# A change to a kernel

A Trainium2 kernel in raw Bass. Each change is traced through the code before it is run; then its result is given, and at the end why.

## The inputs

The reference program's inputs, by name, type and shape:

~~~text
x: float32 [16, 256, 256]
ctx_1024: float32 [16, 256, 256]
g_xattn: float32 [1]
g_ffn: float32 [1]
L0_xattn_W_kv: float32 [512, 256]
L0_xattn_b_kv: float32 [512]
L0_xattn_W_out: float32 [256, 256]
L0_xattn_b_out: float32 [256]
L0_ffn_gate_w: float32 [8, 256]
L0_ffn_w1: float32 [8, 256, 1024]
L0_ffn_w2: float32 [8, 1024, 256]
~~~

## The kernel

This version passes the check below. Parts that the changes do not touch are left out, as marked.

~~~python
from contextlib import ExitStack
import concourse.bass as bass
from concourse import mybir
def flamingo_gated_block_kernel(nc, x, ctx_in, g_xattn, g_ffn, W_kv, b_kv, W_out, b_out, gate_w, w1, w2, out):
    fp32 = mybir.dt.float32
    bf16 = mybir.dt.bfloat16
    f32r = mybir.dt.float32r
    ALU = mybir.AluOpType
    ACT = mybir.ActivationFunctionType
    AX = mybir.AxisListType
    B, T, D = x.shape
    E, _, F = w1.shape
    P = 128
    H = 16
    DK = D // H
    CAP = 2 * T // E
    G = 4
    BG = B // G
    J = T // P
    TG = BG * J
    DC = D // P
    FC = F // P
    EP = E // 2
    HV = 11
    HP = H - HV
    NR = TG + 2
    EPS = 1e-5
    assert 2 * CAP == P and TG == E and BG == 4
    x_t = x.rearrange("b (j p) c -> (b j) p c", p=P)
    c_t = ctx_in.rearrange("b (j p) c -> (b j) p c", p=P)
    o_t = out.rearrange("b (j p) c -> (b j) p c", p=P)
    x2_d = nc.dram_tensor("x2_scratch", [B * J, P, D], fp32).ap()
    Q = 4
    FQ = F // Q
    w1_q = w1.rearrange("e (c p) (q f) -> e q p c f", p=P, q=Q)
    w1x_d = nc.dram_tensor("w1_parts", [E * Q, P, 2, DC, FQ], fp32).ap()
    w2_d = w2.rearrange("e (f p) d -> e p f d", p=P)
    es = ExitStack()
    with es:
        def sb(name, shape, dt=fp32):
            return es.enter_context(nc.sbuf_tensor(name, shape, dt))
        def sb_overlaid(first, second):
            with nc.sbuf_tensor(*first) as one:
                pass
            return one, sb(*second)
        def sem(name):
            return es.enter_context(nc.semaphore(name))
        def sems(name, k):
            return [sem(f"{name}{i}") for i in range(k)]
# ... lines 50 to 58 left out
        woT = sb("woT", [P, DC, D])
        gwT = sb("gwT", [P, DC, E])
        bias_b = sb("bias_b", [3, 3 * D], bf16)
        xt = sb("xt", [P, 4, D])
        ct = sb("ct", [P, 2, D])
        ctT = sb("ctT", [P, DC, P])
        q = sb("q", [P, 2, D])
        kvs = sb("kvs", [P, 2, 2 * D])
        prod_v = sb("prod_v", [P, HV * DK * DK])
        prod_p = sb("prod_p", [P, HP * DK * DK])
        wrow = prod_v[:, 0:6 * D].rearrange("p (a c) -> p a c", c=D)
        bias_row = prod_v[0:1, 6 * D:9 * D]
        gwrow = prod_v[0:E, 9 * D:10 * D]
        bias_pc = prod_p[0:1, :].bitcast(bf16)[:, 0:9 * D].rearrange("o (k n) -> o k n", k=3)
        tree_a = sb("tree_a", [P, HP * DK * 8])
        tree_b = sb("tree_b", [P, HP * DK * 4])
        tree_c = sb("tree_c", [P, HP * DK * 2])
        S = sb("S", [P, H * DK])
        Sc = sb("Sc", [P, H * DK])
        mx = sb("mx", [P, H])
        Ex = sb("Ex", [P, H * DK])
        den = sb("den", [P, H])
        rden = sb("rden", [P, H])
        co = sb("co", [P, D])
# ... lines 83 to 93 left out
        xnT = sb("xnT", [P, DC, P])
        lg = sb("lg", [P, J, BG, E])
# ... lines 96 to 99 left out
        grec = sb("grec", [P, J * BG])
        pr = sb("pr", [P, J, BG, E])
        work, mask, cum = (prod_v[0:BG * E, T * k:T * (k + 1)] for k in range(3))
        top8 = sb("top8", [BG * E, 8])
        spare = sb("spare", [P, 1])
        posm = sb("posm", [P, T])
        posT = sb("posT", [P, J, BG, E])
        Sel, hT = sb_overlaid(("Sel", [P, BG, J, E, CAP], f32r), ("hT", [P, 2, FC, BG * CAP], fp32))
        Gs = sb("Gs", [P, 2, J, E, CAP])
        xin = sb("xin", [P, 2, DC, E, BG, CAP], f32r)
        GT = sb("GT", [P, BG, EP, T])
        w1in, w1s = sb_overlaid(("w1in", [P, Q, 2, DC, FQ], fp32), ("w1s", [P, Q, 2, DC, FQ], f32r))
        w2s = sb("w2s", [P, 2, FC, D])
        ys = sb("ys", [P, 2, 2, D])
        Y = sb("Y", [P, BG, EP, D])
        w1raw = Y
        xr = sb("xr", [P, 4, D])
        bank = [es.enter_context(nc.psum_tensor(f"bank{i}", [P, 512], fp32)) for i in range(8)]
        KV, S0, S1, HB, YB = bank[0:2], bank[2], bank[3], bank[4:6], bank[6:8]
        CB = HB + YB
        setup_loaded, setup_b, gates_tanh = sem("setup_loaded"), sem("setup_b"), sem("gates_tanh")
        ident_ready, consts_ready = sem("ident_ready"), sem("consts_ready")
        setup_t, setup_ev = sem("setup_t"), sem("setup_ev")
        bias_rows, bias_step, bias_moved = sem("bias_rows"), sem("bias_step"), sem("bias_moved")
        mv_set, grec_ready = sem("mv_set"), sem("grec_ready")
        x_loaded, c_loaded = sems("x_loaded", 4), sems("c_loaded", 2)
        ctT_psum, ctT_ready, kv_psum, kvs_ready = sem("ctT_psum"), sem("ctT_ready"), sem("kv_psum"), sem("kvs_ready")
# ... lines 127 to 129 left out
        prodv_s, prodp_s, tree_s = sem("prodv_s"), sem("prodp_s"), sem("tree_s")
        Sv_done, Sp_done, mx_done, Sc_ready, E_ready, den_done, rden_done = (
            sem("Sv_done"), sem("Sp_done"), sem("mx_done"), sem("Sc_ready"), sem("E_ready"), sem("den_done"), sem("rden_done"))
        cov_done, cop_done, con_ready = sem("cov_done"), sem("cop_done"), sem("con_ready")
        coT_psum, coT_ready, wo_psum, x2_ready, x2_stored = (
            sem("coT_psum"), sem("coT_ready"), sem("wo_psum"), sem("x2_ready"), sems("x2_stored", 2))
        xnT_psum, xnT_ready, lg_psum, lg_ready = sem("xnT_psum"), sem("xnT_ready"), sem("lg_psum"), sem("lg_ready")
        gstep, gexp_ready, pr_ready, prT_psum, work_ready, found8, removed8, mask_ready, cum_ready, posm_ready = (
            sem("gstep"), sem("gexp_ready"), sem("pr_ready"), sem("prT_psum"), sem("work_ready"), sem("found8"),
            sem("removed8"), sem("mask_ready"), sem("cum_ready"), sem("posm_ready"))
        posT_psum, posT_ready, sel_ready, gs_ready = sem("posT_psum"), sem("posT_ready"), sem("sel_ready"), sem("gs_ready")
        gt_psum, gt_ready, xin_psum, xin_ready = sem("gt_psum"), sem("gt_ready"), sem("xin_psum"), sem("xin_ready")
        w1_loaded, w2_loaded = sems("w1_loaded", Q), sems("w2_loaded", 2)
        raw_loaded, high_made, low_psum, low_made, parts_stored = (
            sems("raw_loaded", Q), sem("high_made"), sem("low_psum"), sem("low_made"), sems("parts_stored", Q))
        minus_ready, w1_ready = sem("minus_ready"), sem("w1_ready")
        h_psum, h_ready, y_psum, y_ready = sem("h_psum"), sem("h_ready"), sem("y_psum"), sem("y_ready")
        y_moved = [sems("y_moved_even", 2), sems("y_moved_odd", 2)]
        comb_psum, fin_ready = sem("comb_psum"), sem("fin_ready")
        xr_loaded, out_stored = sems("xr_loaded", 4), sems("out_stored", 4)
        out_done = sem("out_done")
        block = es.enter_context(nc.Block())
        @block.sync
        def _(sp):
            def load_x(g, i):
                t = g * TG + i
                if not (isinstance(g, int) and g == 0 and i < 4):
                    sp.wait_ge(x2_ready, t - 3)
                sp.dma_start(xt[:, i % 4, :], x_t[bass.ds(t, 1)].rearrange("o p c -> p (o c)")).then_inc(x_loaded[i % 4], 16)
            def load_c(g, i):
                t = g * TG + i
                if not (isinstance(g, int) and g == 0 and i < 2):
                    sp.wait_ge(ctT_psum, t - 1)
                sp.dma_start(ct[:, i % 2, :], c_t[bass.ds(t, 1)].rearrange("o p c -> p (o c)")).then_inc(c_loaded[i % 2], 16)
            def store_x2(g, i, known=False):
                t = g * TG + i
                if not known:
                    sp.wait_ge(x2_ready, t + 1)
                sp.dma_start(x2_d[bass.ds(t, 1)].rearrange("o p c -> p (o c)"), x2[:, i % 2, :]).then_inc(x2_stored[i % 2], 16)
            def load_w1(g, e, k):
                if not (isinstance(g, int) and g == 0 and e == 0):
                    sp.wait_ge(h_psum, Q * (g * E + e - 1) + k + 1)
                sp.dma_start(w1in[:, k], w1x_d[Q * (e % E) + k]).then_inc(w1_loaded[k], 16)
            def load_raw(e, k):
                if e > 0:
                    sp.wait_ge(low_psum, Q * (e - 1) + k + 1)
                sp.dma_start(w1raw[:, k, 0:DC, :], w1_q[e, k]).then_inc(raw_loaded[k], 16)
            def store_parts(e, k):
                sp.wait_ge(low_made, Q * e + k + 1)
                sp.dma_start(w1x_d[Q * e + k], w1s[:, k].bitcast(fp32)).then_inc(parts_stored[k], 16)
            def load_w2(g, e):
                if not (isinstance(g, int) and g == 0 and e < 2):
                    sp.wait_ge(y_psum, 2 * (g * E + e - 1))
                sp.dma_start(w2s[:, e % 2, :, :], w2_d[e % E]).then_inc(w2_loaded[e % 2], 16)
            def move_y(g, e):
                n = g * E + e
                sp.wait_ge(y_ready, 2 * n + 2)
                for beta in range(2):
                    rows = slice(CAP * (e % 2), CAP * (e % 2) + CAP)
                    sp.dma_start(Y[rows, beta:BG:2, e // 2, :], ys[CAP * beta:CAP * beta + CAP, e % 2, :, :]).then_inc(y_moved[e % 2][beta], 16)
            def finish(g):
                for i in range(TG):
# ... lines 192 to 204 left out
            def store_out(g, i):
                t = g * TG + i
                sp.wait_ge(fin_ready, t + 1)
                sp.dma_start(o_t[bass.ds(t, 1)].rearrange("o p c -> p (o c)"), xr[:, i % 4, :]).then_inc(out_stored[i] if i < 4 else out_done, 16)
            sp.dma_start(ct[:, 0, :], c_t[0]).then_inc(c_loaded[0], 16)
            for a in range(DC):
# ... lines 211 to 214 left out
            sp.dma_start(gwrow[:, :], gate_w).then_inc(setup_loaded, 16)
            sp.dma_start(gates[:, 0:1], g_xattn.rearrange("(a n) -> a n", a=1).broadcast_to([P, 1])).then_inc(setup_b, 16)
            sp.dma_start(gates[:, 1:2], g_ffn.rearrange("(a n) -> a n", a=1).broadcast_to([P, 1])).then_inc(setup_b, 16)
            sp.dma_start(con[0:1, 0:D], b_kv.rearrange("(o a n) -> o a n", o=1, a=2)[:, 0, :]).then_inc(setup_b, 16)
            sp.dma_start(co[0:1, 0:D], b_kv.rearrange("(o a n) -> o a n", o=1, a=2)[:, 1, :]).then_inc(setup_b, 16)
            sp.dma_start(bias_row[0:1, 2 * D:3 * D], b_out.rearrange("(o n) -> o n", o=1)).then_inc(setup_b, 16)
            sp.dma_start(xt[:, 0, :], x_t[0]).then_inc(x_loaded[0], 16)
# ... lines 222 to 231 left out
            def slot_loads(g, i):
                if i + 3 < TG:
                    load_x(g, i + 3)
                if i + 2 < TG:
                    load_c(g, i + 2)
# ... lines 237 to 273 left out
            move_y(G - 1, E - 1)
            finish(G - 1)
            for stored in x2_stored:
                sp.wait_ge(stored, 16 * B * J // 2)
        @block.gpsimd
        def _(pool):
            def share(in0, in1, dst, n_tree, done):
                pv = prod_p[:, :].rearrange("p (h a b) -> p h a b", a=DK, b=DK)
                pool.tensor_tensor(pv, in0, in1, ALU.mult).then_inc(prodp_s, 1)
                pool.wait_ge(prodp_s, n_tree + 1)
                src = prod_p[:, :].rearrange("p (r b) -> p r b", b=DK)
                for k, buf in enumerate((tree_a, tree_b, tree_c)):
                    w = DK >> (k + 1)
                    nxt = buf[:, :].rearrange("p (r b) -> p r b", b=w)
                    pool.tensor_tensor(nxt, src[:, :, 0:w], src[:, :, w:2 * w], ALU.add).then_inc(tree_s, 1)
                    pool.wait_ge(tree_s, 3 * n_tree + k + 1)
                    src = nxt
                pool.tensor_tensor(dst.rearrange("p (r b) -> p r b", b=1), src[:, :, 0:1], src[:, :, 1:2], ALU.add).then_inc(done, 1)
            def rsqrt(n):
                pool.wait_ge(ve_ready, n + 1)
                pool.tensor_tensor(rs[:, :], ve[:, :], neg_half[:, :], ALU.pow).then_inc(rs_ready, 1)
            def tile_of(g, i):
                t = g * TG + i
                qi = q[:, i % 2, :].rearrange("p (h d) -> p h d", d=DK)[:, HV:H, :]
                Kv = kvs[:, i % 2, 0:D].rearrange("p (t d) -> p t d", d=DK)
                Vv = kvs[:, i % 2, D:2 * D].rearrange("p (d t) -> p d t", t=DK)
                Ev = Ex[:, :].rearrange("p (h t) -> p h t", t=DK)[:, HV:H, :]
                full = [P, HP, DK, DK]
                pool.wait_ge(q_ready, t + 1)
                pool.wait_ge(kvs_ready, t + 1)
                if not (isinstance(g, int) and g == 0 and i == 0):
                    pool.wait_ge(Sc_ready, t)
                share(Kv.unsqueeze(1).broadcast_to(full), qi.unsqueeze(2).broadcast_to(full),
                      S[:, HV * DK:H * DK], 2 * t, Sp_done)
                rsqrt(NR * g + i + 1)
                pool.wait_ge(E_ready, t + 1)
                if not (isinstance(g, int) and g == 0 and i == 0):
                    pool.wait_ge(con_ready, t)
                share(Vv.unsqueeze(1).broadcast_to(full), Ev.unsqueeze(2).broadcast_to(full),
                      co[:, HV * DK:H * DK], 2 * t + 1, cop_done)
            def attention(g):
                for i in range(TG):
                    tile_of(g, i)
                rsqrt(NR * g + TG + 1)
            def gated_selection(g):
                for b in range(BG):
                    n = g * BG + b
                    pool.wait_ge(sel_ready, n + 1)
                    if b >= 2:
                        pool.wait_ge(gt_psum, J * (n - 1))
                    for j in range(J):
                        ins = pool.tensor_tensor(Gs[:, b % 2, j], Sel[:, b, j].bitcast(fp32), pr[:, j, b, :].unsqueeze(2).broadcast_to([P, E, CAP]), ALU.mult)
                    ins.then_inc(gs_ready, 1)
            pool.iota(iota1[:, :], pattern=[[1, CAP]], base=1, channel_multiplier=0,
                      allow_small_or_imprecise_dtypes=True).then_inc(consts_ready, 1)
            pool.memset(neg_half[:, :], -0.5).then_inc(consts_ready, 1)
            pool.memset(ident[:, :], 0.0).then_inc(ident_ready, 1)
            pool.wait_ge(ident_ready, 1)
            pool.affine_select(out=ident[:, :], in_=ident[:, :], compare_op=ALU.not_equal, fill=1.0,
                               base=0, pattern=[[-1, P]], channel_multiplier=1).then_inc(ident_ready, 1)
            pool.wait_ge(ident_ready, 2)
            pool.tensor_scalar(minus_ident[:, :], ident[:, :], -1.0, None, ALU.mult).then_inc(minus_ready, 1)
            pool.wait_ge(consts_ready, 2)
            rsqrt(0)
            attention(0)
# ... lines 339 to 344 left out
        def _(dve):
            def first(g, i=0):
                return isinstance(g, int) and g == 0 and i == 0
            def wait_apart(sem, value):
                dve.wait_ge(sem, value)
                dve.memset(spare[:, :], 0.0)
            def products(in0, in1, dst, n, done):
                pv = prod_v[:, :].rearrange("p (h a b) -> p h a b", a=DK, b=DK)
                dve.tensor_tensor(pv, in0, in1, ALU.mult).then_inc(prodv_s, 1)
                dve.wait_ge(prodv_s, n + 1)
                dve.tensor_reduce(dst, prod_v[:, :].rearrange("p (r b) -> p r b", b=DK), axis=AX.X, op=ALU.add).then_inc(done, 1)
            def stats(g, i_x, i_x2):
                if i_x is not None:
                    t = g * TG + i_x
                    dve.wait_ge(x_loaded[i_x % 4], 16 * (g * (TG // 4) + i_x // 4) + 16)
                    dve.bn_stats(st1[:, :], xt[:, i_x % 4, :]).then_inc(st_x, 1)
                    wait_apart(st_x, t + 1)
                    dve.bn_aggr(mv[:, 0, :], st1[:, :]).then_inc(mv_ready, 1)
                if i_x2 is not None:
                    t = g * TG + i_x2
                    dve.wait_ge(x2_ready, t + 1)
                    dve.bn_stats(st2[:, :], x2[:, i_x2 % 2, :]).then_inc(st_x2, 1)
                    wait_apart(st_x2, t + 1)
                    dve.bn_aggr(mv[:, 1, :], st2[:, :]).then_inc(mv_ready, 1)
                done = (TG if i_x is None else i_x + 1) + (0 if i_x2 is None else i_x2 + 1)
                dve.wait_ge(mv_ready, 2 * TG * g + done)
                dve.tensor_scalar(ve[:, :], mv[:, :, 1], EPS, None, ALU.add).then_inc(ve_ready, 1)
            def make_q(g, i):
                dve.tensor_scalar(q[:, i % 2, :], xt[:, i % 4, :], mv[:, 0, 0:1], rs[:, 0:1], ALU.subtract, ALU.mult).then_inc(q_ready, 1)
            def make_xn(g, i):
                if i == 0:
                    dve.wait_ge(xin_psum, 2 * DC * BG * g)
                dve.tensor_scalar(xn[:, i % 2, :], x2[:, i % 2, :], mv[:, 1, 0:1], rs[:, 1:2], ALU.subtract, ALU.mult).then_inc(xn_ready, 1)
            def split_xn(g, i):
                dve.wait_ge(xnh_ready, g * TG + i + 1)
                dve.tensor_tensor(xnl[:, i, :], xn[:, i % 2, :], xnh[:, i, :].bitcast(fp32), ALU.subtract).then_inc(xnl_ready, 1)
            def residual(g, i):
                t = g * TG + i
                dve.wait_ge(wo_psum, t + 1)
                if not (isinstance(g, int) and g == 0 and i < 2):
                    dve.wait_ge(x2_stored[i % 2], 16 * (g * (TG // 2) + i // 2))
                dve.scalar_tensor_tensor(x2[:, i % 2, :], S0[:, 0:D], tanh_g[:, 0:1], xt[:, i % 4, :],
                                         ALU.mult, ALU.add).then_inc(x2_ready, 1)
            def tile_of(g, i):
                t = g * TG + i
                full = [P, HV, DK, DK]
                kvp = KV[i % 2]
                Kp = kvp[:, 0:D].rearrange("p (t d) -> p t d", d=DK)
                Vp = kvp[:, D:2 * D].rearrange("p (d t) -> p d t", t=DK)
                qi = q[:, i % 2, :].rearrange("p (h d) -> p h d", d=DK)[:, 0:HV, :]
                Ev = Ex[:, :].rearrange("p (h t) -> p h t", t=DK)
                dve.wait_ge(kvs_ready, t + 1)
                dve.wait_ge(q_ready, t + 1)
                products(Kp.unsqueeze(1).broadcast_to(full), qi.unsqueeze(2).broadcast_to(full), S[:, 0:HV * DK], 2 * t, Sv_done)
                if i > 0:
                    residual(g, i - 1)
                stats(g, i + 1 if i + 1 < TG else None, i - 1 if i > 0 else None)
                dve.wait_ge(Sp_done, t + 1)
                dve.wait_ge(Sv_done, t + 1)
                Sv = S[:, :].rearrange("p (h t) -> p h t", t=DK)
                dve.reduce_max(mx[:, :], Sv, AX.X).then_inc(mx_done, 1)
                dve.wait_ge(mx_done, t + 1)
                if not first(g, i):
                    dve.wait_ge(E_ready, t)
                dve.tensor_tensor(Sc[:, :].rearrange("p (h t) -> p h t", t=DK), Sv,
                                  mx[:, :].unsqueeze(2).broadcast_to([P, H, DK]), ALU.subtract).then_inc(Sc_ready, 1)
                dve.wait_ge(rs_ready, NR * g + i + 2)
                if i + 1 < TG:
                    if not (isinstance(g, int) and g == 0 and i == 0):
                        dve.wait_ge(cop_done, t)
                    make_q(g, i + 1)
                if i > 0:
                    make_xn(g, i - 1)
                dve.wait_ge(E_ready, t + 1)
                dve.tensor_reduce(den[:, :], Ev, axis=AX.X, op=ALU.add).then_inc(den_done, 1)
                products(Vp.unsqueeze(1).broadcast_to(full), Ev[:, 0:HV, :].unsqueeze(2).broadcast_to(full), co[:, 0:HV * DK], 2 * t + 1, cov_done)
                if i > 0:
                    split_xn(g, i - 1)
                dve.wait_ge(den_done, t + 1)
                dve.reciprocal(rden[:, :], den[:, :]).then_inc(rden_done, 1)
                dve.wait_ge(rden_done, t + 1)
                dve.wait_ge(cop_done, t + 1)
                dve.wait_ge(cov_done, t + 1)
                if not first(g, i):
                    dve.wait_ge(coT_psum, t)
                dve.tensor_tensor(con[:, :].rearrange("p (h d) -> p h d", d=DK), co[:, :].rearrange("p (h d) -> p h d", d=DK),
                                  rden[:, :].unsqueeze(2).broadcast_to([P, H, DK]), ALU.mult).then_inc(con_ready, 1)
            def first_q(g):
                dve.wait_ge(rs_ready, NR * g + 1)
                make_q(g, 0)
            def end_attention(g):
                residual(g, TG - 1)
                stats(g, None, TG - 1)
                dve.wait_ge(rs_ready, NR * g + NR)
                make_xn(g, TG - 1)
                split_xn(g, TG - 1)
            def gate_softmax(g):
                v8 = lambda m: m[:, :, :, :].rearrange("p j b e -> p (j b) e")
                bc = lambda m: m[:, :].unsqueeze(2).broadcast_to([P, J * BG, E])
                dve.wait_ge(lg_ready, TG * g + TG)
                dve.reduce_max(gmx[:, :], v8(lg), AX.X).then_inc(gstep, 1)
                dve.wait_ge(gstep, 3 * g + 1)
                dve.tensor_tensor(v8(lgs), v8(lg), bc(gmx), ALU.subtract).then_inc(gstep, 1)
                dve.wait_ge(gexp_ready, g + 1)
                dve.reduce_sum(gsum[:, :], v8(pe_), AX.X).then_inc(gstep, 1)
                dve.wait_ge(gstep, 3 * g + 3)
                dve.reciprocal(grec[:, :], gsum[:, :]).then_inc(grec_ready, 1)
                dve.wait_ge(grec_ready, g + 1)
                dve.tensor_tensor(v8(pr), v8(pe_), bc(grec), ALU.mult).then_inc(pr_ready, 1)
            def choose_tokens(g, gl):
                dve.wait_ge(prT_psum, g + 1)
                dve.tensor_copy(work[:, :], S1[0:BG * E, 0:T]).then_inc(work_ready, 1)
                wait_apart(work_ready, g + 1)
                for r in range(CAP // 8):
# ... lines 459 to 466 left out
                dve.wait_ge(mask_ready, g + 1)
                dve.tensor_tensor_scan(cum[:, :], ones_f[0:BG * E, :], mask[:, :], 0.0, ALU.mult, ALU.add).then_inc(cum_ready, 1)
                dve.wait_ge(cum_ready, g + 1)
                dve.tensor_tensor(posm[0:BG * E, :], cum[:, :], mask[:, :], ALU.mult).then_inc(posm_ready, 1)
                if gl is not None:
                    last_sum(gl, TG - 1)
            def last_sum(g, i):
                dve.wait_ge(comb_psum, g * TG + i + 1)
                dve.wait_ge(xr_loaded[i % 4], 16 * (g * (TG // 4) + i // 4) + 16)
                dve.scalar_tensor_tensor(xr[:, i % 4, :], CB[i % 4][:, 0:D], tanh_g[:, 1:2], xr[:, i % 4, :],
                                         ALU.mult, ALU.add).then_inc(fin_ready, 1)
            def selection(g):
                dve.wait_ge(posT_psum, g + 1)
                dve.tensor_copy(posT[:, :, :, :].rearrange("p j b e -> p j (b e)"),
                                S0[:, 0:T].rearrange("p (j n) -> p j n", j=J)[:, :, 0:BG * E]).then_inc(posT_ready, 1)
                dve.wait_ge(posT_ready, g + 1)
                for b in range(BG):
                    for j in range(J):
                        ins = dve.tensor_tensor(Sel[:, b, j], iota1[:, :].unsqueeze(1).broadcast_to([P, E, CAP]),
                                                posT[:, j, b, :].unsqueeze(2).broadcast_to([P, E, CAP]), ALU.is_equal)
                    ins.then_inc(sel_ready, 1)
            dve.memset(ones_f[:, :], 1.0).then_inc(consts_ready, 1)
            dve.memset(ones_b[:, :], 1.0).then_inc(consts_ready, 1)
            dve.memset(posm[:, :], 0.0).then_inc(consts_ready, 1)
            dve.wait_ge(setup_b, 5 * 16)
            for half, row in enumerate((con, co)):
                src = row[0:1, 0:D].rearrange("o (t d two) -> o two t d", d=DK, two=2)
                hk = H // 2
                dve.tensor_copy(bias_row[0:1, D // 2 * half:D // 2 * (half + 1)].rearrange("o (t d) -> o t d", d=DK), src[:, 0])
                dve.tensor_copy(bias_row[0:1, D:2 * D].rearrange("o (d t) -> o t d", t=H)[:, hk * half:hk * (half + 1), :], src[:, 1]).then_inc(bias_rows, 1)
            dve.wait_ge(bias_rows, 2)
            for k in range(3):
# ... lines 499 to 503 left out
            for c in range(DC):
# ... lines 505 to 507 left out
                dve.tensor_copy(wkvT[:, c, D:2 * D].rearrange("p (d t) -> p t d", t=H),
                                src[:, D:2 * D].rearrange("p (t d) -> p t d", d=DK)).then_inc(setup_ev, 1)
                dve.wait_ge(setup_t, 2 * c + 2)
                src = bank[5 + 2 * c]
                dve.tensor_copy(woT[:, c, :], src[:, 0:D])
                dve.tensor_copy(gwT[:, c, :], src[:, D:D + E]).then_inc(setup_ev, 1)
            dve.memset(mv[:, 1, :], 1.0).then_inc(mv_set, 1)
            dve.wait_ge(mv_set, 1)
# ... lines 516 to 536 left out
        def _(act):
            def copy(dst, src, done):
                act.activation(dst, src, ACT.Copy).then_inc(done, 1)
            def take_ctT(g, i):
                act.wait_ge(ctT_psum, g * TG + i + 1)
                copy(ctT[:, :, :].rearrange("p c t -> p (c t)"), S0[:, 0:D], ctT_ready)
            def take_kv(g, i):
                t = g * TG + i
                act.wait_ge(kv_psum, t + 1)
                if not (isinstance(g, int) and g == 0 and i < 2):
                    act.wait_ge(cop_done, t - 1)
                copy(kvs[:, i % 2, :], KV[i % 2][:, :], kvs_ready)
            def exponentials(g, i):
                t = g * TG + i
                act.wait_ge(Sc_ready, t + 1)
                if not (isinstance(g, int) and g == 0 and i == 0):
                    act.wait_ge(cov_done, t)
                    act.wait_ge(cop_done, t)
                act.activation(Ex[:, :], Sc[:, :], ACT.Exp, scale=DK ** -0.5).then_inc(E_ready, 1)
            def take_coT(g, i):
                act.wait_ge(coT_psum, g * TG + i + 1)
                copy(coT[:, :, :].rearrange("p c t -> p (c t)"), S1[:, 0:D], coT_ready)
            def round_xn(g, i):
                act.wait_ge(xn_ready, g * TG + i + 1)
                copy(xnh[:, i, :], xn[:, i % 2, :], xnh_ready)
            def take_xnT(g, i):
                act.wait_ge(xnT_psum, g * TG + i + 1)
                copy(xnT[:, :, :].rearrange("p c t -> p (c t)"), S1[:, 0:D], xnT_ready)
            def take_logits(g, i):
                act.wait_ge(lg_psum, g * TG + i + 1)
                copy(lg[:, i % J, i // J, :], S0[:, 0:E], lg_ready)
            def gelu(g, e, k):
                act.wait_ge(h_psum, Q * (g * E + e) + k + 1)
                if e < 2 and k == 0:
                    act.wait_ge(gs_ready, BG * g + 2 * (e + 1))
                act.activation(hT[:, e % 2, 2 * k:2 * k + 2, :].rearrange("p f n -> p (f n)"), HB[k % 2][:, :], ACT.Gelu).then_inc(h_ready, 1)
            def take_y(g, e, pair):
                n = g * E + e
                act.wait_ge(y_psum, 2 * n + pair + 1)
                if e >= 2:
                    for beta in range(2):
                        act.wait_ge(y_moved[e % 2][beta], 16 * (g * (E // 2) + e // 2))
                copy(ys[:, e % 2, pair, :], YB[pair][:, 0:D], y_ready)
            def take_xin(g, b):
                for m in range(2 * DC):
                    act.wait_ge(xin_psum, 2 * DC * (g * BG + b) + m + 1)
                    copy(xin[:, m // DC, m % DC, :, b, :], HB[m % 2][:, :].rearrange("p (e s) -> p e s", e=E), xin_ready)
            def type_w1(g, e, k):
                n = g * E + e
                act.wait_ge(w1_loaded[k], 16 * (n + 1))
                copy(w1s[:, k], w1in[:, k], w1_ready)
            def make_high(e, k):
                act.wait_ge(raw_loaded[k], 16 * (e + 1))
                if e > 0:
                    act.wait_ge(parts_stored[k], 16 * e)
                copy(w1s[:, k, 0], w1raw[:, k, 0:DC, :], high_made)
            def take_low(e, k):
                act.wait_ge(low_psum, Q * e + k + 1)
                copy(w1s[:, k, 1], CB[k][:, :].rearrange("p (c f) -> p c f", c=DC), low_made)
            def split_w1(e, ks):
                for k in ks:
                    make_high(e, k)
                for k in ks:
                    take_low(e, k)
            def take_GT(g, b):
                for j in range(J):
                    act.wait_ge(gt_psum, J * (g * BG + b) + j + 1)
                    copy(GT[:, b, :, P * j:P * (j + 1)], YB[j][:, :].rearrange("p (e t) -> p e t", e=EP), gt_ready)
            def begin_experts(g):
                for b in range(BG):
                    take_xin(g, b)
                    if b > 0:
                        take_GT(g, b - 1)
            def gate_exp(g):
                act.wait_ge(gstep, 3 * g + 2)
                act.activation(pe_[:, :, :, :].rearrange("p j b e -> p (j b e)"),
                               lgs[:, :, :, :].rearrange("p j b e -> p (j b e)"), ACT.Exp).then_inc(gexp_ready, 1)
# ... lines 614 to 664 left out
            def first_loads(g):
                for i in range(2):
                    act.dma_start(ct[:, i, :], c_t[bass.ds(g * TG + i, 1)].rearrange("o p c -> p (o c)")).then_inc(c_loaded[i], 16)
                for i in range(3):
                    act.dma_start(xt[:, i, :], x_t[bass.ds(g * TG + i, 1)].rearrange("o p c -> p (o c)")).then_inc(x_loaded[i], 16)
# ... lines 670 to 685 left out
        def _(pe):
            def transposes(dst, src, n):
                for c in range(n):
                    ins = pe.transpose(dst[:, P * c:P * (c + 1)], src[:, P * c:P * (c + 1)], ident[:, :])
                return ins
            def ctx_transposes(g, i):
                t = g * TG + i
                pe.wait_ge(c_loaded[i % 2], 16 * (g * (TG // 2) + i // 2) + 16)
                if i == 1 and not isinstance(g, int):
                    pe.wait_ge(posT_ready, g)
                elif i >= 3:
                    pe.wait_ge(lg_ready, t - 2)
                transposes(S0, ct[:, i % 2, :], DC).then_inc(ctT_psum, 1)
            def project_kv(g, i):
                t = g * TG + i
                pe.wait_ge(ctT_ready, t + 1)
                if not (isinstance(g, int) and g == 0 and i < 2):
                    pe.wait_ge(cov_done, t - 1)
                for c in range(DC):
                    pe.matmul(KV[i % 2][:, :], ctT[:, c, :], wkvT[:, c, :], start=(c == 0), stop=False)
                pe.matmul(KV[i % 2][:, :], ones_b[:, :], bias_b[:, 0:2 * D], start=False, stop=True).then_inc(kv_psum, 1)
            def co_transposes(g, i):
                t = g * TG + i
                pe.wait_ge(con_ready, t + 1)
                if i == 0 and not isinstance(g, int):
                    pe.wait_ge(work_ready, g)
                transposes(S1, con[:, :], DC).then_inc(coT_psum, 1)
            def project_out(g, i):
                pe.wait_ge(coT_ready, g * TG + i + 1)
                for c in range(DC):
                    pe.matmul(S0[:, 0:D], coT[:, c, :], woT[:, c, :], start=(c == 0), stop=False)
                pe.matmul(S0[:, 0:D], ones_b[:, :], bias_b[:, 2 * D:3 * D], start=False, stop=True).then_inc(wo_psum, 1)
            def xn_transposes(g, i):
                pe.wait_ge(xn_ready, g * TG + i + 1)
                transposes(S1, xn[:, i % 2, :], DC).then_inc(xnT_psum, 1)
            def logits(g, i):
                pe.wait_ge(xnT_ready, g * TG + i + 1)
                for c in range(DC):
                    ins = pe.matmul(S0[:, 0:E], xnT[:, c, :], gwT[:, c, :], start=(c == 0), stop=(c == DC - 1))
                ins.then_inc(lg_psum, 1)
            def hidden(g, e, k):
                n = g * E + e
                pe.wait_ge(w1_ready, Q * n + k + 1)
                if e == 0 and k < 2:
                    pe.wait_ge(xin_ready, 2 * DC * BG * (g + 1))
                else:
                    pe.wait_ge(h_ready, 4 * n + k - 1)
                terms = [(c, w, x_) for c in range(DC) for w, x_ in ((0, 0), (0, 1), (1, 0))]
                for f in range(2):
                    for m, (c, w, x_) in enumerate(terms):
                        ins = pe.matmul(HB[k % 2][:, D * f:D * (f + 1)], w1s[:, k, w, c, P * f:P * (f + 1)],
                                        xin[:, x_, c, e, :, :].rearrange("p b s -> p (b s)"), start=(m == 0), stop=(m == len(terms) - 1))
                ins.then_inc(h_psum, 1)
            def outputs(g, e, pair):
                n = g * E + e
# ... lines 741 to 747 left out
                for f in range(FC):
                    ins = pe.matmul(YB[pair][:, 0:D], hT[:, e % 2, f, P * pair:P * (pair + 1)], w2s[:, e % 2, f, :],
                                    start=(f == 0), stop=(f == FC - 1))
                ins.then_inc(y_psum, 1)
            def gather(g, b):
                n = g * BG + b
                pe.wait_ge(sel_ready, n + 1)
                for m in range(2 * DC):
                    if b > 0 or m >= 2:
                        pe.wait_ge(xin_ready, 2 * DC * n + m - 1)
                    part, c = (xnh, xnl)[m // DC], m % DC
                    for j in range(J):
                        ins = pe.matmul(HB[m % 2][:, :], part[:, J * b + j, P * c:P * (c + 1)],
                                        Sel[:, b, j, :, :].rearrange("p e s -> p (e s)"), start=(j == 0), stop=(j == J - 1))
                    ins.then_inc(xin_psum, 1)
            def gate_transposes(g, b):
                n = g * BG + b
                pe.wait_ge(gs_ready, n + 1)
                for j in range(J):
                    if b > 0:
                        pe.wait_ge(gt_ready, J * (n - 1) + j + 1)
                    transposes(YB[j], Gs[:, b % 2, j, :, :].rearrange("p e s -> p (e s)"), EP).then_inc(gt_psum, 1)
            def begin_experts(g):
                for b in range(BG):
                    gather(g, b)
                    if b > 0:
                        gate_transposes(g, b - 1)
            def combine(g, i):
                b, j = i // J, i % J
                if i == 0:
                    for moved in y_moved[0] + y_moved[1]:
                        pe.wait_ge(moved, 16 * (E // 2) * (g + 1))
                    pe.wait_ge(y_ready, 2 * E * (g + 1))
                if i >= 4:
                    pe.wait_ge(fin_ready, TG * g + i - 3)
                for ep in range(EP):
                    ins = pe.matmul(CB[i % 4][:, 0:D], GT[:, b, ep, P * j:P * (j + 1)], Y[:, b, ep, :],
                                    start=(ep == 0), stop=(ep == EP - 1))
                ins.then_inc(comb_psum, 1)
            def low_part(e, k):
                pe.wait_ge(high_made, Q * e + k + 1)
                if e > 0:
                    pe.wait_ge(low_made, Q * (e - 1) + k + 1)
                pe.matmul(CB[k][:, :], ident[:, :], w1raw[:, k, 0:DC, :].rearrange("p c f -> p (c f)"), start=True, stop=False)
                pe.matmul(CB[k][:, :], minus_ident[:, :], w1s[:, k, 0].rearrange("p c f -> p (c f)"),
                          start=False, stop=True).then_inc(low_psum, 1)
# ... lines 794 to 822 left out
            def end_attention(g, gf):
# ... lines 824 to 832 left out
                for j in range(J):
                    ins = pe.transpose(S1[0:BG * E, P * j:P * (j + 1)], pr[:, j, :, :].rearrange("p b e -> p (b e)"), ident[:, :])
                ins.then_inc(prT_psum, 1)
                if gf is not None:
                    for i in range(TG):
                        combine(gf, i)
            def position_transposes(g):
                pe.wait_ge(posm_ready, g + 1)
                for j in range(J):
                    ins = pe.transpose(S0[:, P * j:P * (j + 1)], posm[:, P * j:P * (j + 1)], ident[:, :])
                ins.then_inc(posT_psum, 1)
            pe.wait_ge(ident_ready, 2)
            pe.wait_ge(setup_loaded, 7 * 16)
            for c in range(DC):
                cols = slice(P * c, P * (c + 1))
                for a in range(4):
                    ins = pe.transpose(bank[4 + 2 * c][:, P * a:P * (a + 1)], wrow[:, a, cols], ident[:, :])
                ins.then_inc(setup_t, 1)
                for a in range(2):
                    pe.transpose(bank[5 + 2 * c][:, P * a:P * (a + 1)], wrow[:, 4 + a, cols], ident[:, :])
# ... lines 853 to 874 left out
_INS = ['x', 'ctx_1024', 'g_xattn', 'g_ffn', 'L0_xattn_W_kv', 'L0_xattn_b_kv', 'L0_xattn_W_out', 'L0_xattn_b_out',
        'L0_ffn_gate_w', 'L0_ffn_w1', 'L0_ffn_w2']
_OUTS = [((16, 256, 256), 'float32')]
def kernel(**inputs):
# ... lines 879 to 884 left out
    for name in _INS:
        a = _np.ascontiguousarray(inputs[name])
        arrays[f"in_{name}_dram"] = a
        args.append(nc.dram_tensor(f"in_{name}_dram", a.shape, _mybir.dt.from_np(a.dtype), kind="ExternalInput").ap())
    for i, (shape, dtype) in enumerate(_OUTS):
        dt = _mybir.dt.from_np(_np.dtype(dtype))
        args.append(nc.dram_tensor(f"out_{i}_dram", shape, dt, kind="ExternalOutput").ap())
# ... lines 892 to 896 left out
~~~

## The check

Each version is built for the chip and then run in the instruction-level simulator with its race detector on. The run must end, and the outputs must be finite and agree with the reference within bounds. A version can fail by a data race, a semaphore race, a deadlock, NaN or inf, wrong values, a read of memory that it has not written, or a refusal by the build. The simulator fills memory that was never written with NaN and refuses most reads of bytes that still belong to an earlier tile.

## Change 1, to the kernel above

~~~diff
--- before.py
+++ after.py
@@ -21,8 +21,9 @@
     DC = D // P
     FC = F // P
     EP = E // 2
-    HV = 11
-    HP = H - HV
+    HK, HC = 11, 10
+    HP = H - min(HK, HC)
+    BV = 2
     NR = TG + 2
     EPS = 1e-5
     assert 2 * CAP == P and TG == E and BG == 4
@@ -64,7 +65,7 @@
         ctT = sb("ctT", [P, DC, P])
         q = sb("q", [P, 2, D])
         kvs = sb("kvs", [P, 2, 2 * D])
-        prod_v = sb("prod_v", [P, HV * DK * DK])
+        prod_v = sb("prod_v", [P, max(HK, HC) * DK * DK])
         prod_p = sb("prod_p", [P, HP * DK * DK])
         wrow = prod_v[:, 0:6 * D].rearrange("p (a c) -> p a c", c=D)
         bias_row = prod_v[0:1, 6 * D:9 * D]
@@ -105,13 +106,13 @@
         posm = sb("posm", [P, T])
         posT = sb("posT", [P, J, BG, E])
         Sel, hT = sb_overlaid(("Sel", [P, BG, J, E, CAP], f32r), ("hT", [P, 2, FC, BG * CAP], fp32))
-        Gs = sb("Gs", [P, 2, J, E, CAP])
         xin = sb("xin", [P, 2, DC, E, BG, CAP], f32r)
         GT = sb("GT", [P, BG, EP, T])
         w1in, w1s = sb_overlaid(("w1in", [P, Q, 2, DC, FQ], fp32), ("w1s", [P, Q, 2, DC, FQ], f32r))
         w2s = sb("w2s", [P, 2, FC, D])
         ys = sb("ys", [P, 2, 2, D])
         Y = sb("Y", [P, BG, EP, D])
+        Gs = Y[:, :, :, :].rearrange("p b e t -> p b (e t)").rearrange("p b (j e s) -> p b j e s", j=J, e=E)
         w1raw = Y
         xr = sb("xr", [P, 4, D])
         bank = [es.enter_context(nc.psum_tensor(f"bank{i}", [P, 512], fp32)) for i in range(8)]
@@ -137,7 +138,8 @@
         gstep, gexp_ready, pr_ready, prT_psum, work_ready, found8, removed8, mask_ready, cum_ready, posm_ready = (
             sem("gstep"), sem("gexp_ready"), sem("pr_ready"), sem("prT_psum"), sem("work_ready"), sem("found8"),
             sem("removed8"), sem("mask_ready"), sem("cum_ready"), sem("posm_ready"))
-        posT_psum, posT_ready, sel_ready, gs_ready = sem("posT_psum"), sem("posT_ready"), sem("sel_ready"), sem("gs_ready")
+        posT_psum, posT_ready, sel_ready = sem("posT_psum"), sem("posT_ready"), sem("sel_ready")
+        gs_ready, gsv_ready = sem("gs_ready"), sem("gsv_ready")
         gt_psum, gt_ready, xin_psum, xin_ready = sem("gt_psum"), sem("gt_ready"), sem("xin_psum"), sem("xin_ready")
         w1_loaded, w2_loaded = sems("w1_loaded", Q), sems("w2_loaded", 2)
         raw_loaded, high_made, low_psum, low_made, parts_stored = (
@@ -277,14 +279,16 @@
                 sp.wait_ge(stored, 16 * B * J // 2)
         @block.gpsimd
         def _(pool):
-            def share(in0, in1, dst, n_tree, done):
-                pv = prod_p[:, :].rearrange("p (h a b) -> p h a b", a=DK, b=DK)
+            def share(heads, in0, in1, dst, n_tree, done):
+                full = [P, heads, DK, DK]
+                in0, in1 = in0.unsqueeze(1).broadcast_to(full), in1.unsqueeze(2).broadcast_to(full)
+                pv = prod_p[:, 0:heads * DK * DK].rearrange("p (h a b) -> p h a b", a=DK, b=DK)
                 pool.tensor_tensor(pv, in0, in1, ALU.mult).then_inc(prodp_s, 1)
                 pool.wait_ge(prodp_s, n_tree + 1)
-                src = prod_p[:, :].rearrange("p (r b) -> p r b", b=DK)
+                src = prod_p[:, 0:heads * DK * DK].rearrange("p (r b) -> p r b", b=DK)
                 for k, buf in enumerate((tree_a, tree_b, tree_c)):
                     w = DK >> (k + 1)
-                    nxt = buf[:, :].rearrange("p (r b) -> p r b", b=w)
+                    nxt = buf[:, 0:heads * DK * w].rearrange("p (r b) -> p r b", b=w)
                     pool.tensor_tensor(nxt, src[:, :, 0:w], src[:, :, w:2 * w], ALU.add).then_inc(tree_s, 1)
                     pool.wait_ge(tree_s, 3 * n_tree + k + 1)
                     src = nxt
@@ -294,35 +298,29 @@
                 pool.tensor_tensor(rs[:, :], ve[:, :], neg_half[:, :], ALU.pow).then_inc(rs_ready, 1)
             def tile_of(g, i):
                 t = g * TG + i
-                qi = q[:, i % 2, :].rearrange("p (h d) -> p h d", d=DK)[:, HV:H, :]
+                qi = q[:, i % 2, :].rearrange("p (h d) -> p h d", d=DK)[:, HK:H, :]
                 Kv = kvs[:, i % 2, 0:D].rearrange("p (t d) -> p t d", d=DK)
                 Vv = kvs[:, i % 2, D:2 * D].rearrange("p (d t) -> p d t", t=DK)
-                Ev = Ex[:, :].rearrange("p (h t) -> p h t", t=DK)[:, HV:H, :]
-                full = [P, HP, DK, DK]
+                Ev = Ex[:, :].rearrange("p (h t) -> p h t", t=DK)[:, HC:H, :]
                 pool.wait_ge(q_ready, t + 1)
                 pool.wait_ge(kvs_ready, t + 1)
                 if not (isinstance(g, int) and g == 0 and i == 0):
                     pool.wait_ge(Sc_ready, t)
-                share(Kv.unsqueeze(1).broadcast_to(full), qi.unsqueeze(2).broadcast_to(full),
-                      S[:, HV * DK:H * DK], 2 * t, Sp_done)
+                share(H - HK, Kv, qi, S[:, HK * DK:H * DK], 2 * t, Sp_done)
                 rsqrt(NR * g + i + 1)
                 pool.wait_ge(E_ready, t + 1)
                 if not (isinstance(g, int) and g == 0 and i == 0):
                     pool.wait_ge(con_ready, t)
-                share(Vv.unsqueeze(1).broadcast_to(full), Ev.unsqueeze(2).broadcast_to(full),
-                      co[:, HV * DK:H * DK], 2 * t + 1, cop_done)
+                share(H - HC, Vv, Ev, co[:, HC * DK:H * DK], 2 * t + 1, cop_done)
             def attention(g):
                 for i in range(TG):
                     tile_of(g, i)
                 rsqrt(NR * g + TG + 1)
             def gated_selection(g):
-                for b in range(BG):
-                    n = g * BG + b
-                    pool.wait_ge(sel_ready, n + 1)
-                    if b >= 2:
-                        pool.wait_ge(gt_psum, J * (n - 1))
+                for b in range(BG - BV):
+                    pool.wait_ge(sel_ready, g * BG + b + 1)
                     for j in range(J):
-                        ins = pool.tensor_tensor(Gs[:, b % 2, j], Sel[:, b, j].bitcast(fp32), pr[:, j, b, :].unsqueeze(2).broadcast_to([P, E, CAP]), ALU.mult)
+                        ins = pool.tensor_tensor(Gs[:, b, j], Sel[:, b, j].bitcast(fp32), pr[:, j, b, :].unsqueeze(2).broadcast_to([P, E, CAP]), ALU.mult)
                     ins.then_inc(gs_ready, 1)
             pool.iota(iota1[:, :], pattern=[[1, CAP]], base=1, channel_multiplier=0,
                       allow_small_or_imprecise_dtypes=True).then_inc(consts_ready, 1)
@@ -348,11 +346,13 @@
             def wait_apart(sem, value):
                 dve.wait_ge(sem, value)
                 dve.memset(spare[:, :], 0.0)
-            def products(in0, in1, dst, n, done):
-                pv = prod_v[:, :].rearrange("p (h a b) -> p h a b", a=DK, b=DK)
+            def products(heads, in0, in1, dst, n, done):
+                full = [P, heads, DK, DK]
+                in0, in1 = in0.unsqueeze(1).broadcast_to(full), in1.unsqueeze(2).broadcast_to(full)
+                pv = prod_v[:, 0:heads * DK * DK].rearrange("p (h a b) -> p h a b", a=DK, b=DK)
                 dve.tensor_tensor(pv, in0, in1, ALU.mult).then_inc(prodv_s, 1)
                 dve.wait_ge(prodv_s, n + 1)
-                dve.tensor_reduce(dst, prod_v[:, :].rearrange("p (r b) -> p r b", b=DK), axis=AX.X, op=ALU.add).then_inc(done, 1)
+                dve.tensor_reduce(dst, prod_v[:, 0:heads * DK * DK].rearrange("p (r b) -> p r b", b=DK), axis=AX.X, op=ALU.add).then_inc(done, 1)
             def stats(g, i_x, i_x2):
                 if i_x is not None:
                     t = g * TG + i_x
@@ -387,15 +387,14 @@
                                          ALU.mult, ALU.add).then_inc(x2_ready, 1)
             def tile_of(g, i):
                 t = g * TG + i
-                full = [P, HV, DK, DK]
                 kvp = KV[i % 2]
                 Kp = kvp[:, 0:D].rearrange("p (t d) -> p t d", d=DK)
                 Vp = kvp[:, D:2 * D].rearrange("p (d t) -> p d t", t=DK)
-                qi = q[:, i % 2, :].rearrange("p (h d) -> p h d", d=DK)[:, 0:HV, :]
+                qi = q[:, i % 2, :].rearrange("p (h d) -> p h d", d=DK)[:, 0:HK, :]
                 Ev = Ex[:, :].rearrange("p (h t) -> p h t", t=DK)
                 dve.wait_ge(kvs_ready, t + 1)
                 dve.wait_ge(q_ready, t + 1)
-                products(Kp.unsqueeze(1).broadcast_to(full), qi.unsqueeze(2).broadcast_to(full), S[:, 0:HV * DK], 2 * t, Sv_done)
+                products(HK, Kp, qi, S[:, 0:HK * DK], 2 * t, Sv_done)
                 if i > 0:
                     residual(g, i - 1)
                 stats(g, i + 1 if i + 1 < TG else None, i - 1 if i > 0 else None)
@@ -417,7 +416,7 @@
                     make_xn(g, i - 1)
                 dve.wait_ge(E_ready, t + 1)
                 dve.tensor_reduce(den[:, :], Ev, axis=AX.X, op=ALU.add).then_inc(den_done, 1)
-                products(Vp.unsqueeze(1).broadcast_to(full), Ev[:, 0:HV, :].unsqueeze(2).broadcast_to(full), co[:, 0:HV * DK], 2 * t + 1, cov_done)
+                products(HC, Vp, Ev[:, 0:HC, :], co[:, 0:HC * DK], 2 * t + 1, cov_done)
                 if i > 0:
                     split_xn(g, i - 1)
                 dve.wait_ge(den_done, t + 1)
@@ -485,6 +484,11 @@
                         ins = dve.tensor_tensor(Sel[:, b, j], iota1[:, :].unsqueeze(1).broadcast_to([P, E, CAP]),
                                                 posT[:, j, b, :].unsqueeze(2).broadcast_to([P, E, CAP]), ALU.is_equal)
                     ins.then_inc(sel_ready, 1)
+                dve.wait_ge(sel_ready, BG * (g + 1))
+                for b in range(BG - BV, BG):
+                    for j in range(J):
+                        ins = dve.tensor_tensor(Gs[:, b, j], Sel[:, b, j].bitcast(fp32), pr[:, j, b, :].unsqueeze(2).broadcast_to([P, E, CAP]), ALU.mult)
+                    ins.then_inc(gsv_ready, 1)
             dve.memset(ones_f[:, :], 1.0).then_inc(consts_ready, 1)
             dve.memset(ones_b[:, :], 1.0).then_inc(consts_ready, 1)
             dve.memset(posm[:, :], 0.0).then_inc(consts_ready, 1)
@@ -564,11 +568,12 @@
                 copy(xnT[:, :, :].rearrange("p c t -> p (c t)"), S1[:, 0:D], xnT_ready)
             def take_logits(g, i):
                 act.wait_ge(lg_psum, g * TG + i + 1)
-                copy(lg[:, i % J, i // J, :], S0[:, 0:E], lg_ready)
+                copy(lg[:, i % J, i // J, :], S1[:, D:D + E], lg_ready)
             def gelu(g, e, k):
                 act.wait_ge(h_psum, Q * (g * E + e) + k + 1)
                 if e < 2 and k == 0:
-                    act.wait_ge(gs_ready, BG * g + 2 * (e + 1))
+                    act.wait_ge(gs_ready, (BG - BV) * (g + 1))
+                    act.wait_ge(gsv_ready, BV * (g + 1))
                 act.activation(hT[:, e % 2, 2 * k:2 * k + 2, :].rearrange("p f n -> p (f n)"), HB[k % 2][:, :], ACT.Gelu).then_inc(h_ready, 1)
             def take_y(g, e, pair):
                 n = g * E + e
@@ -693,8 +698,6 @@
                 pe.wait_ge(c_loaded[i % 2], 16 * (g * (TG // 2) + i // 2) + 16)
                 if i == 1 and not isinstance(g, int):
                     pe.wait_ge(posT_ready, g)
-                elif i >= 3:
-                    pe.wait_ge(lg_ready, t - 2)
                 transposes(S0, ct[:, i % 2, :], DC).then_inc(ctT_psum, 1)
             def project_kv(g, i):
                 t = g * TG + i
@@ -720,8 +723,10 @@
                 transposes(S1, xn[:, i % 2, :], DC).then_inc(xnT_psum, 1)
             def logits(g, i):
                 pe.wait_ge(xnT_ready, g * TG + i + 1)
+                if not (isinstance(g, int) and g == 0 and i == 0):
+                    pe.wait_ge(lg_ready, g * TG + i)
                 for c in range(DC):
-                    ins = pe.matmul(S0[:, 0:E], xnT[:, c, :], gwT[:, c, :], start=(c == 0), stop=(c == DC - 1))
+                    ins = pe.matmul(S1[:, D:D + E], xnT[:, c, :], gwT[:, c, :], start=(c == 0), stop=(c == DC - 1))
                 ins.then_inc(lg_psum, 1)
             def hidden(g, e, k):
                 n = g * E + e
@@ -762,11 +767,14 @@
                     ins.then_inc(xin_psum, 1)
             def gate_transposes(g, b):
                 n = g * BG + b
-                pe.wait_ge(gs_ready, n + 1)
+                if b < BG - BV:
+                    pe.wait_ge(gs_ready, (BG - BV) * g + b + 1)
+                else:
+                    pe.wait_ge(gsv_ready, BV * g + b - (BG - BV) + 1)
                 for j in range(J):
                     if b > 0:
                         pe.wait_ge(gt_ready, J * (n - 1) + j + 1)
-                    transposes(YB[j], Gs[:, b % 2, j, :, :].rearrange("p e s -> p (e s)"), EP).then_inc(gt_psum, 1)
+                    transposes(YB[j], Gs[:, b, j, :, :].rearrange("p e s -> p (e s)"), EP).then_inc(gt_psum, 1)
             def begin_experts(g):
                 for b in range(BG):
                     gather(g, b)
~~~

### Trace

1. Hunks in order.
- `HV` becomes `HK=11`, `HC=10`; `HP=6`; `BV=2`.
- `prod_v` stays 11 heads; `prod_p` and the trees grow with `HP`.
- `Gs` loses its own tensor and becomes a view of `Y`, four slots instead of two.
- New semaphore `gsv_ready`.
- Pool `share` takes `heads`: 5 for `S`, 6 for `co`.
- Pool `gated_selection` covers b=0,1; the `gt_psum` wait goes.
- DVE `products` takes `heads`: 11 for `S`, 10 for `co`.
- DVE `selection` writes `Gs` for b=2,3.
- `take_logits` reads `S1[:, D:D + E]`.
- `gelu` waits on `gs_ready` and `gsv_ready`.
- `ctx_transposes` loses `pe.wait_ge(lg_ready, t - 2)`.
- `logits` writes `S1` and waits on `lg_ready`.
- `gate_transposes` picks a semaphore by b.

2. Sizes. B=16, T=256, D=256, J=2, BG=4, TG=E=8, CAP=64, DK=16, EP=4, DC=2. `Y` holds 4·256=1024 fp32 per b, and j·e·s=2·8·64=1024, so the view fits. `prod_p` grows 1024 B, the trees 512+256+128 B, and `Gs` frees 8192 B. Space shrinks.

3. Head split. `S` gets 0:176 from DVE and 176:256 from pool; `co` gets 0:160 and 160:256. With heads=6, `tree_a` uses 6·16·8=768, its full size. Both tensors are fully covered, and the increments per call are unchanged.

4. Semaphore counts. `gs_ready` rises 2 per group: waits 2g+1 and 2g+2 for b=0,1, and `gelu` waits 2(g+1). `gsv_ready` for b=2,3 waits 2g+1 and 2g+2. At g=3 both end at 8. DVE's `dve.wait_ge(sel_ready, BG * (g + 1))` covers its own `Sel` writes, and `pr` was written by DVE long before, behind later waits. The `hT` overlay on `Sel` is guarded by both waits. The DVE operands are all SBUF and start at partition 0, so they are legal.

5. Can `Gs` writes overtake readers of `Y`? `combine(gf)` is issued in PE `end_attention`, before `position_transposes(g)`. The `posT_psum` increment sits on the last transpose, and the Trainium skill, "TensorE: Matmul & The Clock Gate", states that matmuls start and end in program order. `selection` waits on `posT_psum`, and pool waits on `sel_ready`, so both writers follow `combine` and, through its `y_moved` waits, the earlier moves. The call order on PE is left out. `w1raw` use is also left out; its reads are ACT's copy in `make_high` and PE matmuls in `low_part`.

6. Can `move_y` overwrite `Gs` early? `move_y(g, 0)` waits on `y_ready` 2n+2, which follows `outputs` on PE. `gate_transposes(g, 3)` is not in the printed `begin_experts`; its place is left out. It writes `YB`, which `outputs` also uses, so it must be drained before `outputs(g,0,·)`. This stays closed only as far as that placement holds.

7. The removed wait. It kept transposes into `S0` away from ACT's read of the logits in `S0`. That read has left `S0`, so no `S0` hazard comes from it. It also fixes the PE order: `ctx_transposes(i)` waits for tile i−3's logits copy, so `logits(i-3)` is issued before it.

8. Logits now share bank `S1` with `coT` and `xnT` transposes and the `pr` transposes. The Trainium skill, "PSUM — Partial Sum Buffer", states that two engines on one bank and quadrant collide even at disjoint columns. Each pairing is therefore checked.
- `logits(i)` write against `take_xnT(i)`: closed by `pe.wait_ge(xnT_ready, g * TG + i + 1)`.
- `logits(i)` against `take_logits(i-1)`: closed by the new `lg_ready` wait.
- `start=True` clears written-bits in `S1`; no group is open there, since transposes overwrite.
- `logits(i)` against `take_coT`: `project_out` waits on `coT_ready` for its own tile. Whether a `co_transposes` stands between it and `logits` is in the left-out slot order.

9. The remaining pairing: `take_logits(i)` reads `S1` while the next PE write into `S1` arrives. That write is `co_transposes` or `xn_transposes(i+1)`.
- `co_transposes(j)` waits only on `con_ready` j+1 (plus `work_ready` at i=0). `xn_transposes` waits only on `xn_ready`.
- DVE trip t makes `xn(t-1)` mid-trip, then waits `E_ready` t+1, then raises `con_ready` t+1 at its end.
- Trip t=1: `xn(0)` is made, PE transposes it, ACT copies `xnT(0)`, PE runs `logits(0)`, ACT runs `take_logits(0)`. The next `S1` write is `co_transposes(1)`, or `xn_transposes(1)` if `logits` is placed later.
- The chain to `con_ready` passes through ACT only at `exponentials(t)` (`E_ready`), `take_kv` (`kvs_ready`) and `round_xn(t-1)` (`xnh_ready`, via `split_xn`). None of these three instructions waits on `lg_ready`.
- `take_logits(i)` is ordered before that write if ACT issues it ahead of an instruction in this chain. ACT's order is left out.

10. What the old code says about that order. The old wait `lg_ready ≥ t-2` before `ctx_transposes(t)` shows that nothing else ordered `take_logits(t-3)` before that PE point. `slot_loads` fetches `ct` two ahead and `project_kv(i)` waits on `cov_done` t−1, so `ctx_transposes(t)` belongs near trip t−1 or t−2, the trip in which `logits(t-3)` can first run. For t=3, `xn(0)` comes in trip 1, so `logits(0)` and `ctx_transposes(3)` are close neighbours in trip 1 or early trip 2. PE passed that wait before going on, so every later PE instruction, `S1` writes included, followed `take_logits(0)`.

11. After the change that barrier is gone, and the new wait comes only at `logits(i+1)`, after `xn_transposes(i+1)` has already written `S1`. Two cases follow.
- `logits(0)` before `co_transposes(1)`: `con_ready` 2 needs `E_ready` 2 and `xnh_ready` 1. Both ACT instructions depend only on `Sc_ready` 2 and `xn_ready` 1, so they naturally precede `take_logits(0)`. The write and the read are unordered: a bank conflict.
- `logits(0)` after `project_out(1)`: the next writes are `xn_transposes(1)`, needing `xn_ready` 2 from trip 2, and `co_transposes(2)`. `make_xn(1)` precedes the `E_ready` 3 wait and depends on ACT only through `kvs_ready` 3 and `E_ready` 2. `take_kv(2)` waits on `cop_done` 1 and runs early. No printed line orders `take_logits(0)` before `xn_transposes(1)`.

12. Tail of the group. `pr` transposes into `S1` follow `pr_ready`, which follows `dve.wait_ge(lg_ready, TG * g + TG)`; that pairing is ordered. The next group's `logits(0)` follows `xnT_ready`, after the `work_ready` wait in `co_transposes`.

13. Weighing. Counts, shapes, space and the `Gs` alias hold on the printed lines, and no wait cycle appears. The printed lines leave ACT's read `copy(lg[...], S1[:, D:D + E], lg_ready)` unordered against the next PE transpose into bank `S1`, in both placements, from the first tiles of group 0. An unseen ACT order, or a detector tracking columns rather than banks, could close it, as the columns 256:264 and 0:256 are disjoint. The forecast is a PSUM bank conflict reported as a data race.

Verdict before the run: it fails with a data race (chance of passing: 38 in 100).

### Result

The version failed with a data race.

~~~text
PsumBankConflict: PSUM bank conflict (core 0): PE WRITE(bank3) and the earlier Activation READ(bank3) both use PSUM bank 3, partitions 0-31, and nothing orders them: the earlier instruction is Activation instruction #29 and engine PE is only synchronized with Activation instructions through #28.
Prior Instruction I-2637 : ACT Activation wait:S[lg_psum]>=1 out=[dt.float32@lg_set:[[64, 128], [1, 8]]] in=[dt.float32@bank3_set+256:[[512, 128], [1, 8]], 0, 1, 0] func=ActivationFunctionType.Copy  update:S[lg_ready]++1
Current Instruction I-3859 :  PE Matmult wait:S[con_ready]>=2 out=[dt.float32@bank3_set:[[512, 128], [1, 128]]] in=[dt.float32@ident_set:[[128, 128], [1, 128]], dt.float32@con_set:[[256, 128], [1, 128]]] start_tensor_calc=True stop_tensor_calc=True is_transpose=True tile_size=(128, 128) tile_position=(0, 0) 
~~~

## Trying a fix

Step 11, first case: PE's `wait:S[con_ready]>=2` is `co_transposes` of tile 1, and Activation #29, waiting `lg_psum>=1`, is `take_logits` of tile 0; both use bank3, `S1`. PE must wait for `lg_ready` before each later tile's `co_transposes`, which also shields `xn_transposes`.

~~~diff
--- before.py
+++ after.py
@@ -713,4 +713,6 @@
                 if i == 0 and not isinstance(g, int):
                     pe.wait_ge(work_ready, g)
+                if i > 0:
+                    pe.wait_ge(lg_ready, t)
                 transposes(S1, con[:, :], DC).then_inc(coT_psum, 1)
             def project_out(g, i):
~~~

The wait for `lg_ready` at t closes every earlier logits read before `co_transposes`. `xn_transposes` of the same tile follows through `wo_psum` and `xn_ready`. The failing run shows `logits(0)` issued before tile 1's transposes, so no deadlock there; later tiles likely share that order. The larger risk is a hidden fault: `Gs` lies over `Y` and `w1raw`, whose last readers in group 0 are partly left out. A pass is more likely than not. Chance of passing: 73 in 100.

The patched version passed the check.

The pass confirms the `lg_ready` order in the simulator; the patched version was not run on a chip. It cures the fault: for `i > 0`, PE's `co_transposes` can no longer overlap the previous tile's logits copy. The forecast guessed the later tiles' order in left-out lines; a run without deadlock bears it out, since those logits must precede the new wait. The wait in `logits` is now redundant; no second place needs mending. All other parts of the change stay.

## Why change 1 failed

The deciding rule is in the Trainium skill, "PSUM — Partial Sum Buffer": two engines must not use one bank and quadrant together, even at disjoint columns. Before the change the logits lay in `S0`, so their copy shared no bank with the transposes into `S1`.

By that page a chip is harmed whenever the two accesses overlap: status 1004 and mostly wrong reads (not run).

The trace in hindsight. Step 11's first case decided it and named the reported pair. These claims are false as worded. Step 9, "passes through ACT only at": `residual` waits on `wo_psum`, which follows `coT_ready` from `take_coT`. Step 11, "depend only on `Sc_ready` 2 and `xn_ready` 1": `exponentials` also waits on `cov_done` 1 and `cop_done` 1; DVE waits for both in trip 0, before `Sc_ready` 2, so that case's conclusion stands. Step 11, "only through `kvs_ready` 3 and `E_ready` 2": `take_coT` enters through `wo_psum` 2, and `round_xn(0)` through the `xnh_ready` 1 wait in trip 1. Steps 5, 6 and 10 rested on left-out call order; step 10's barrier over `S1` writes remains a guess, and a wait in the old code does not show that nothing else gave the order. The message settles step 13's doubts: Activation's order closes nothing, and the detector tracks banks. The patched version keeps the `Gs` alias and leaves the `S0` wait out, clearing steps 5 to 7 in the simulator only.

To carry over. When a matmul output moves into spare columns of a PSUM bank that already has users, check that the next PE write to that bank in the quadrants that the copy reads, at any columns, is ordered after the copy that reads the moved output. Check also that the moved matmul is ordered against the other engines' accesses to the same bank and quadrants. A wait placed only before the next write to the same columns can come too late.
